# First full version: eight streamed adjacency passes with fp16 hi/lo splitting, a gated pass and per-chunk epilogues on five engines

A Trainium2 kernel in raw Bass, reviewed for correctness before it was run.

## The reference

~~~python
import numpy as np
import jax
import jax.numpy as jnp
def _softmax(x, axis=-1):
    return jax.nn.softmax(x, axis=axis)
def _gelu(x):
    return jax.nn.gelu(x, approximate=True)
def _silu(x):
    return jax.nn.silu(x)
def _sigmoid(x):
    return jax.nn.sigmoid(x)
def _layernorm(x, axis=-1, eps=1e-05):
    m = jnp.mean(x, axis=axis, keepdims=True)
    v = jnp.var(x, axis=axis, keepdims=True)
    return (x - m) / jnp.sqrt(v + eps)
def _scatter_add(tgt, idx, src, axis=0):
    return tgt.at[idx].add(src)
def _segment_sum(src, seg, n):
    return jax.ops.segment_sum(src, seg, n)
kernel_name = 'mk_adj_resnorm_d4_adj_r2_1ef789'
def setup_inputs(seed: int=0):
    np.random.seed(seed)
    _w = jnp.asarray
    def _rec_inputs():
        import jax
        import jax.numpy as jnp
        _gk = jax.random.key(seed)
        x = -0.000929 + 1 * jax.random.normal(jax.random.fold_in(_gk, 1), (4096, 128), jnp.float32)
        _a = jax.random.bernoulli(jax.random.fold_in(_gk, 2), 0.00195312, (4096, 4096))
        _a = jnp.logical_or(_a, jnp.swapaxes(_a, -1, -2))
        _a = jnp.logical_or(_a, jnp.eye(4096, dtype=bool))
        _af = _a.astype(jnp.float32)
        _af = _af * jax.random.uniform(jax.random.fold_in(_gk, 3), (4096, 4096), jnp.float32, 0.05, 0.0598829)
        adj = _af
        return (x, adj)
    x, adj = _rec_inputs()
    def _L0_gnn_setup():
        import jax, jax.numpy as jnp
        import numpy as np
        N, F_DIM, H_DIM = (4096, 128, 128)
        def _gwnn_layer(features, wavelets, wavelets_inv, W, filt):
            xw = features @ W
            spec = wavelets_inv @ xw
            spec = filt[:, None] * spec
            return wavelets @ spec
        key = jax.random.key(seed)
        ks = jax.random.split(key, 7)
        inp = {'input': jax.random.normal(ks[0], (N, F_DIM), dtype=jnp.float32), 'wavelets': jax.random.normal(ks[1], (N, N), dtype=jnp.float32) / np.sqrt(N), 'wavelets_inv': jax.random.normal(ks[2], (N, N), dtype=jnp.float32) / np.sqrt(N), 'W1': jax.random.uniform(ks[3], (F_DIM, H_DIM), dtype=jnp.float32, minval=-np.sqrt(6.0 / (F_DIM + H_DIM)), maxval=np.sqrt(6.0 / (F_DIM + H_DIM))), 'f1': jax.random.uniform(ks[4], (N,), dtype=jnp.float32, minval=0.9, maxval=1.1), 'W2': jax.random.uniform(ks[5], (H_DIM, H_DIM), dtype=jnp.float32, minval=-np.sqrt(6.0 / (H_DIM + H_DIM)), maxval=np.sqrt(6.0 / (H_DIM + H_DIM))), 'f2': jax.random.uniform(ks[6], (N,), dtype=jnp.float32, minval=0.9, maxval=1.1)}
        return inp
    _L0_gnn_all = _L0_gnn_setup()
    _L0_gnn_in = {k: v for k, v in _L0_gnn_all.items() if k in ('W1', 'f1', 'W2', 'f2')}
    del _L0_gnn_all
    def _L1_gnn_setup():
        import jax, jax.numpy as jnp
        import numpy as np
        N = 8192
        F_IN = 128
        F_OUT = 128
        key = jax.random.key(seed)
        k1, k2, k3 = jax.random.split(key, 3)
        x = jax.random.normal(k1, (N, F_IN), dtype=jnp.float32)
        adj = jax.random.uniform(k2, (N, N), dtype=jnp.float32)
        stdv = 1.0 / np.sqrt(F_OUT)
        w = jax.random.uniform(k3, (2 * F_IN, F_OUT), dtype=jnp.float32, minval=-stdv, maxval=stdv)
        return {'input': x, 'adj': adj, 'weight': w}
    _L1_gnn_all = _L1_gnn_setup()
    _L1_gnn_in = {k: v for k, v in _L1_gnn_all.items() if k in ('weight',)}
    del _L1_gnn_all
    def _L2_gnn_setup():
        import jax, jax.numpy as jnp
        import numpy as np
        import math
        N = 4096
        D_IN = 128
        H = 128
        GATE_TEMPERATURE = 1.0
        LN_EPS = 1e-05
        key = jax.random.key(seed)
        ks = jax.random.split(key, 10)
        s_msg = 1.0 / math.sqrt(D_IN)
        s_gate = 1.0 / math.sqrt(H)
        s_upd = 1.0 / math.sqrt(D_IN + H)
        return {'node_features': jax.random.normal(ks[0], (N, D_IN), dtype=jnp.float32), 'adj_matrix': jax.random.uniform(ks[1], (N, N), dtype=jnp.float32), 'recency_prior': jax.random.uniform(ks[2], (N, N), dtype=jnp.float32), 'W_msg': jax.random.uniform(ks[3], (D_IN, H), jnp.float32, -s_msg, s_msg), 'b_msg': jax.random.uniform(ks[4], (H,), jnp.float32, -s_msg, s_msg), 'W_q': jax.random.uniform(ks[5], (H, H), jnp.float32, -s_gate, s_gate), 'W_k': jax.random.uniform(ks[6], (H, H), jnp.float32, -s_gate, s_gate), 'gate_bias': jnp.float32(-1.0), 'W_upd': jax.random.uniform(ks[7], (D_IN + H, H), jnp.float32, -s_upd, s_upd), 'b_upd': jax.random.uniform(ks[8], (H,), jnp.float32, -s_upd, s_upd), 'ln_gamma': jnp.ones((H,), jnp.float32), 'ln_beta': jnp.zeros((H,), jnp.float32)}
    _L2_gnn_all = _L2_gnn_setup()
    _L2_gnn_in = {k: v for k, v in _L2_gnn_all.items() if k in ('W_msg', 'b_msg', 'W_q', 'W_k', 'gate_bias', 'W_upd', 'b_upd', 'ln_gamma', 'ln_beta')}
    del _L2_gnn_all
    def _L3_gnn_setup():
        import jax, jax.numpy as jnp
        import numpy as np
        N = 8192
        U = 128
        AVG_DEGREE = 32
        key = jax.random.key(seed)
        kx, ka, kw = jax.random.split(key, 3)
        x = jax.random.normal(kx, (N, U), dtype=jnp.float32)
        adj = (jax.random.uniform(ka, (N, N)) < AVG_DEGREE / N).astype(jnp.float32)
        W = jax.random.normal(kw, (U, U), dtype=jnp.float32) * 0.05
        b = jnp.zeros((U,), dtype=jnp.float32)
        return {'x': x, 'adj': adj, 'W': W, 'b': b}
    _L3_gnn_all = _L3_gnn_setup()
    _L3_gnn_in = {k: v for k, v in _L3_gnn_all.items() if k in ('W', 'b')}
    del _L3_gnn_all
    return {'x': x, 'adj': adj, 'L0_gnn_W1': _L0_gnn_in['W1'], 'L0_gnn_f1': _L0_gnn_in['f1'], 'L0_gnn_W2': _L0_gnn_in['W2'], 'L0_gnn_f2': _L0_gnn_in['f2'], 'L1_gnn_weight': _L1_gnn_in['weight'], 'L2_gnn_W_msg': _L2_gnn_in['W_msg'], 'L2_gnn_b_msg': _L2_gnn_in['b_msg'], 'L2_gnn_W_q': _L2_gnn_in['W_q'], 'L2_gnn_W_k': _L2_gnn_in['W_k'], 'L2_gnn_gate_bias': _L2_gnn_in['gate_bias'], 'L2_gnn_W_upd': _L2_gnn_in['W_upd'], 'L2_gnn_b_upd': _L2_gnn_in['b_upd'], 'L2_gnn_ln_gamma': _L2_gnn_in['ln_gamma'], 'L2_gnn_ln_beta': _L2_gnn_in['ln_beta'], 'L3_gnn_W': _L3_gnn_in['W'], 'L3_gnn_b': _L3_gnn_in['b']}
def reference(x, adj, L0_gnn_W1, L0_gnn_f1, L0_gnn_W2, L0_gnn_f2, L1_gnn_weight, L2_gnn_W_msg, L2_gnn_b_msg, L2_gnn_W_q, L2_gnn_W_k, L2_gnn_gate_bias, L2_gnn_W_upd, L2_gnn_b_upd, L2_gnn_ln_gamma, L2_gnn_ln_beta, L3_gnn_W, L3_gnn_b):
    import jax
    import jax.numpy as jnp
    def _L0_gnn_ref(input, wavelets, wavelets_inv, W1, f1, W2, f2):
        import jax, jax.numpy as jnp
        import numpy as np
        N, F_DIM, H_DIM = (4096, 128, 128)
        def _gwnn_layer(features, wavelets, wavelets_inv, W, filt):
            xw = features @ W
            spec = wavelets_inv @ xw
            spec = filt[:, None] * spec
            return wavelets @ spec
        h1 = jax.nn.relu(_gwnn_layer(input, wavelets, wavelets_inv, W1, f1))
        out = _gwnn_layer(h1, wavelets, wavelets_inv, W2, f2)
        return out
    def _L1_gnn_ref(input, adj, weight):
        import jax, jax.numpy as jnp
        import numpy as np
        N = 8192
        F_IN = 128
        F_OUT = 128
        support = adj @ input
        h = jnp.concatenate([input, support], axis=1)
        return h @ weight
    def _L2_gnn_ref(node_features, adj_matrix, recency_prior, W_msg, b_msg, W_q, W_k, gate_bias, W_upd, b_upd, ln_gamma, ln_beta):
        import jax, jax.numpy as jnp
        import numpy as np
        import math
        N = 4096
        D_IN = 128
        H = 128
        GATE_TEMPERATURE = 1.0
        LN_EPS = 1e-05
        messages = node_features @ W_msg + b_msg
        q = messages @ W_q
        k = messages @ W_k
        scale = math.sqrt(H) * max(GATE_TEMPERATURE, 1e-06)
        logits = q @ k.T / scale + gate_bias
        probs = jax.nn.sigmoid(logits)
        gates_masked = probs * adj_matrix * recency_prior
        aggregated = gates_masked @ messages
        updated = jnp.concatenate([node_features, aggregated], axis=1) @ W_upd + b_upd
        updated = jax.nn.relu(updated)
        mu = jnp.mean(updated, axis=-1, keepdims=True)
        var = jnp.var(updated, axis=-1, keepdims=True)
        out = (updated - mu) * jax.lax.rsqrt(var + LN_EPS) * ln_gamma + ln_beta
        return out
    def _L3_gnn_ref(x, adj, W, b):
        import jax, jax.numpy as jnp
        import numpy as np
        N = 8192
        U = 128
        AVG_DEGREE = 32
        adj = jax.lax.stop_gradient(adj)
        neigh1 = adj @ x
        x1 = jax.nn.swish(neigh1 @ W + b)
        neigh2 = adj @ x1
        x2 = jax.nn.swish(neigh2 @ W + b)
        return x2
    x = _layernorm(x + _L0_gnn_ref(x, adj, adj, L0_gnn_W1, L0_gnn_f1, L0_gnn_W2, L0_gnn_f2), axis=-1)
    x = _layernorm(x + _L1_gnn_ref(x, adj, L1_gnn_weight), axis=-1)
    x = _layernorm(x + _L2_gnn_ref(x, adj, adj, L2_gnn_W_msg, L2_gnn_b_msg, L2_gnn_W_q, L2_gnn_W_k, L2_gnn_gate_bias, L2_gnn_W_upd, L2_gnn_b_upd, L2_gnn_ln_gamma, L2_gnn_ln_beta), axis=-1)
    x = _layernorm(x + _L3_gnn_ref(x, adj, L3_gnn_W, L3_gnn_b), axis=-1)
    return x
_drawn_inputs = setup_inputs
def setup_inputs(seed=0):
    import zlib
    import numpy as np
    out = dict(_drawn_inputs(seed))
    spreads = {'L2_gnn_ln_gamma': (1.0, 0.2), 'L2_gnn_ln_beta': (0.0, 0.1), 'L3_gnn_b': (0.0, 0.1)}
    factors = {'L0_gnn_W1': 4.282,
     'L0_gnn_f1': 200.0,
     'L0_gnn_f2': 200.0,
     'L2_gnn_W_msg': 8.0,
     'L2_gnn_b_msg': 200.0,
     'L2_gnn_W_q': 38.594,
     'L2_gnn_W_k': 8.0,
     'L3_gnn_W': 3.314}
    for name, (base, spread) in spreads.items():
        noise = np.random.default_rng([zlib.crc32(name.encode()), seed]).standard_normal(out[name].shape)
        drawn = base * np.exp(spread * noise) if base else spread * noise
        out[name] = jnp.asarray(drawn.astype(out[name].dtype))
    for name, factor in factors.items():
        out[name] = (out[name] * factor).astype(out[name].dtype)
    return out
~~~

## The kernel

A first version; none has passed the check yet.

The kernel runs the four residual graph layers as eight passes over the 4096 by 4096 adjacency, streamed through a four-slot ring and split into fp16 high and low parts so that three matmuls recover near-fp32 products. Each pass works in four chunks of 1024 nodes. The epilogue of a finished chunk (evacuation, projection, layer norm, next operand) is spread over the steps of the following chunk by per-engine stage tables. Pass 6 builds its matrix on the fly from sigmoid logits and squared adjacency. Semaphore targets are computed in closed form by `nth`, so that rolled loops and unrolled passes share one numbering.

~~~python
from collections import namedtuple
from contextlib import ExitStack
import concourse.bass as bass
from concourse import mybir
P = 128
N = 4096
F = 128
NB = N // P
CH = 1024
NC = N // CH
CB = CH // P
SJ = 2
STEPS = NB // SJ
RING = 4
BANK = 512
HALVES = CH // BANK
PASSES = 8
GATED = 6
AHEAD = 2
A_EXP = 10
G_EXP = 12
Y_EXP = [3, -2, 0, -5, 5, 2, 5, 5]
Q_EXP, K_EXP = 0, 2
LN_EPS = 1e-5
NEWTON = 3
ALU = mybir.AluOpType
ACT = mybir.ActivationFunctionType
AX = mybir.AxisListType.X
F32 = mybir.dt.float32
F16 = mybir.dt.float16
PER_CHUNK = {
    "x_T": {4: 1, 5: 1},
    "rows": {0: 1, 1: 1, 2: 1, 3: 1, 4: 2, 5: 6, 6: 1, 7: 1, 8: 1},
    "zt": {p: 1 for p in range(1, 9)},
    "val": {1: 1, 3: 1, 4: 1, 5: 1, 6: 1, 7: 1, 8: 1},
    "nonlin": {6: 1, 7: 1, 8: 1},
    "swished": {7: 1, 8: 1},
    "resid": {8: 1},
    "affine": {6: 3},
    "ln": {4: 1, 5: 1, 6: 2, 8: 1},
    "yhi": {p: 1 for p in range(0, 8)},
    "ylo": {p: 1 for p in range(0, 8)},
    "msg": {5: 1},
    "qk": {5: 2},
    "xsave": {4: 1, 5: 1, 6: 1, 8: 1},
}
def nth(stage, p, ic, k=0):
    per = PER_CHUNK[stage]
    return NC * sum(n for q, n in per.items() if q < p) + per[p] * ic + k + 1
def plain_chunk(p, ic):
    return NC * (p - 1 if p < GATED else p - 2) + ic
Chunk = namedtuple("Chunk", "p ic src half buf level")
def build(nc, adj, x, xt, W1, f1, W2, f2, Wcat, W_msg, b_msg, W_q, W_k, gate_bias, W_upd, b_upd, ln_g, ln_b, W3, b3, out):
    with ExitStack() as ctx:
        def sb(name, shape, dt=F32):
            return ctx.enter_context(nc.sbuf_tensor(name, shape, dt))
        def sem(name):
            return ctx.enter_context(nc.semaphore(name))
        a_ring = sb("a_ring", [P, RING, SJ, CH])
        a_hi = sb("a_hi", [P, RING, SJ, CH], F16)
        a_lo = sb("a_lo", [P, RING, SJ, CH], F16)
        y_hi = sb("y_hi", [P, 2, N], F16)
        y_lo = sb("y_lo", [P, 2, N], F16)
        x_rows = sb("x_rows", [P, NB, F])
        x_T = sb("x_T", [P, N])
        qT_hi, qT_lo = sb("qT_hi", [P, N], F16), sb("qT_lo", [P, N], F16)
        kT_hi, kT_lo = sb("kT_hi", [P, N], F16), sb("kT_lo", [P, N], F16)
        gates = sb("gates", [P, 2, CH])
        a_sq = sb("a_sq", [P, 2, CH])
        z_T = sb("z_T", [P, CH])
        val = sb("val", [P, CB, F])
        tmp = sb("tmp", [P, CB, F])
        m_T = tmp[:, :, :].rearrange("p b f -> p (b f)")
        xn = sb("xn", [P, CB, F])
        stats = sb("stats", [P, 8, CB])
        ident = sb("ident", [P, P])
        w1, w2, w3 = sb("w1", [P, F]), sb("w2", [P, F]), sb("w3", [P, F])
        wcat, wupd = sb("wcat", [P, 2, F]), sb("wupd", [P, 2, F])
        wmsg, wq, wk = sb("wmsg", [P, F]), sb("wq", [P, F]), sb("wk", [P, F])
        f1c, f2c = sb("f1c", [P, NB]), sb("f2c", [P, NB])
        bmsg, gbias = sb("bmsg", [P, 1]), sb("gbias", [P, 1])
        bupd, gam, bet, b3r = sb("bupd", [P, F]), sb("gam", [P, F]), sb("bet", [P, F]), sb("b3r", [P, F])
        acc = ctx.enter_context(nc.psum_tensor("acc", [P, 2, CH], F32))
        logits = ctx.enter_context(nc.psum_tensor("logits", [P, CH], F32))
        rows = ctx.enter_context(nc.psum_tensor("rows", [P, CB, F], F32))
        rows_flat = rows[:, :, :].rearrange("p b f -> p (b f)")
        s_small = sem("small_loaded")
        s_xt = sem("xt_loaded")
        s_a = [sem(f"a_loaded{i}") for i in range(RING)]
        s_id0, s_id = sem("ident_zero"), sem("ident_ready")
        s_ahi, s_alo, s_mm = sem("a_hi_ready"), sem("a_lo_ready"), sem("step_multiplied")
        s_lg, s_pr, s_sq = sem("logits_ready"), sem("probs_ready"), sem("a_sq_ready")
        s_g, s_ghi, s_glo, s_gm = sem("gates_ready"), sem("g_hi_ready"), sem("g_lo_ready"), sem("gates_multiplied")
        s_rows, s_xT = sem("rows_written"), sem("x_T_saved")
        s_zt, s_val, s_nl, s_sw = sem("z_T_ready"), sem("val_ready"), sem("nonlinearity_done"), sem("swish_done")
        s_res, s_aff = sem("residual_added"), sem("affine_done")
        s_sum, s_mean, s_cen, s_sqr = sem("ln_sum"), sem("ln_mean"), sem("ln_centred"), sem("ln_squared")
        s_ss, s_var, s_rstd, s_ln = sem("ln_sum_sq"), sem("ln_var"), sem("ln_rstd"), sem("ln_done")
        s_root, s_inv, s_newton = sem("ln_root"), sem("ln_inverse"), sem("ln_newton")
        s_yhi, s_y = sem("y_hi_ready"), sem("y_ready")
        s_msg, s_qkhi, s_qk = sem("m_T_ready"), sem("qk_hi_ready"), sem("qk_ready")
        s_xs, s_out = sem("x_saved"), sem("out_stored")
        small = [(x_rows[:, :, :], x), (w1[:], W1), (w2[:], W2), (w3[:], W3), (wmsg[:], W_msg), (wq[:], W_q),
                 (wk[:], W_k), (wcat[:, :, :], Wcat.rearrange("(t k) n -> k t n", t=2)),
                 (wupd[:, :, :], W_upd.rearrange("(t k) n -> k t n", t=2)), (f1c[:], f1), (f2c[:], f2),
                 (bmsg[:], b_msg.rearrange("(k a) -> k a", a=1)), (gbias[:], gate_bias.partition_broadcast(P)),
                 (bupd[:], b_upd.partition_broadcast(P)), (gam[:], ln_g.partition_broadcast(P)),
                 (bet[:], ln_b.partition_broadcast(P)), (b3r[:], b3.partition_broadcast(P))]
        SMALL = 16 * len(small)
        def blk(t, b):
            return t[:, b * P:(b + 1) * P]
        def over_blocks(v):
            return v[:, :].unsqueeze(1).to_broadcast([P, CB, F])
        def over_features(v):
            return v.unsqueeze(2).to_broadcast([P, CB, F])
        def x_chunk(ic):
            return x_rows[:, bass.ds(ic * CB, CB), :]
        def schedule(eng, plain, gated, stages, lead, gated_lead):
            def stream(at, ended):
                first = gated_lead if at.p == GATED else lead
                step = gated if at.p == GATED else plain
                for jp in range(STEPS):
                    epilogue = [(op, ended) for op in (stages(ended.p).get(jp - first, []) if ended else [])]
                    if step:
                        step(at, jp, epilogue)
                    else:
                        run(epilogue)
            def static(p, ic):
                return Chunk(p, ic, ic, ic % 2, (p - 1) % 2, p - 1)
            stream(static(1, 0), None)
            for p in range(1, PASSES + 1):
                if p in (GATED - 1, GATED, PASSES):
                    for ic in range(1, NC):
                        stream(static(p, ic), static(p, ic - 1))
                    if p < PASSES:
                        stream(static(p + 1, 0), static(p, NC - 1))
                elif plain or stages(p):
                    with eng.Fori(0, NC // 2) as r:
                        buf = (p - 1) % 2
                        even, odd = Chunk(p, 2 * r, None, 0, buf, p - 1), Chunk(p, 2 * r + 1, 2 * r + 1, 1, buf, p - 1)
                        after = Chunk(p, 2 * r + 2, 2 - 2 * r, 0, 1 - r if buf else r, p - 1 + r)
                        stream(odd, even)
                        stream(after, odd)
            for tau in sorted(stages(PASSES)):
                run([(op, static(PASSES, NC - 1)) for op in stages(PASSES)[tau]])
        def after_gated(at):
            return at.p == GATED + 1 and isinstance(at.ic, int) and at.ic == 0
        def run(epilogue):
            for op, ended in epilogue:
                op(ended)
        block = ctx.enter_context(nc.Block())
        @block.sync
        def _(sp):
            sp.dma_start(x_T[:, :], xt).then_inc(s_xt, 16)
            def load(at, jp):
                sp.dma_start(a_ring[:, jp % RING, :, :],
                             adj[bass.ds(at.src, 1), jp].rearrange("o p s c -> (o p) s c")
                             ).then_inc(s_a[jp % RING], 16)
            def plain(at, jp, epilogue):
                n = STEPS * plain_chunk(at.p, at.ic) + jp
                if after_gated(at) and jp < RING:
                    sp.wait_ge(s_sq, NB * NC - SJ * RING + SJ * (jp + 1))
                elif not (isinstance(n, int) and n < RING):
                    sp.wait_ge(s_alo, n - RING + 1)
                load(at, jp)
                run(epilogue)
            def gated(at, jp, epilogue):
                n = STEPS * at.ic + jp
                if n < RING:
                    sp.wait_ge(s_alo, STEPS * plain_chunk(GATED - 1, NC) + jp - RING + 1)
                else:
                    sp.wait_ge(s_sq, SJ * (n - RING + 1))
                load(at, jp)
                run(epilogue)
            def store(ended):
                p, ic = ended.p, ended.ic
                sp.wait_ge(s_xs, nth("xsave", p, ic))
                sp.dma_start(out[:, ic * CB:(ic + 1) * CB, :], x_rows[:, ic * CB:(ic + 1) * CB, :]).then_inc(s_out, 16)
            schedule(sp, plain, gated, lambda p: {12: [store]} if p == PASSES else {}, 3, 1)
            sp.wait_ge(s_out, 16 * NC)
        @block.tensor
        def _(pe):
            def write_rows(products):
                products().then_inc(s_rows, 1)
            def transposes(source):
                def go():
                    for b in range(CB):
                        last = pe.transpose(rows[:, b, :], source(b), ident[:, :])
                    return last
                return go
            def by_node(*terms):
                def go():
                    for b in range(CB):
                        for t, (left, right) in enumerate(terms):
                            last = pe.matmul(rows[:, b, :], left(b), right, start=(t == 0), stop=(t == len(terms) - 1))
                    return last
                return go
            def by_feature(weight, right):
                def go():
                    for h in range(HALVES):
                        last = pe.matmul(rows_flat[:, h * BANK:(h + 1) * BANK], weight, right[:, h * BANK:(h + 1) * BANK],
                                         start=True, stop=True)
                    return last
                return go
            def project(ended):
                p, ic = ended.p, ended.ic
                pe.wait_ge(s_zt, nth("zt", p, ic))
                z = lambda b: blk(z_T, b)
                xT = lambda b: blk(x_T, ic * CB + b)
                terms = {1: transposes(z), 3: transposes(z), 4: transposes(z), 2: by_node((z, w2[:])),
                         7: by_node((z, w3[:])), 8: by_node((z, w3[:]))}
                if p == 5:
                    terms[5] = by_node((xT, wcat[:, 0, :]), (z, wcat[:, 1, :]))
                if p == 6:
                    terms[6] = by_node((xT, wupd[:, 0, :]), (z, wupd[:, 1, :]))
                write_rows(terms[p])
            def x_transposes(ended):
                p, ic = ended.p, ended.ic
                pe.wait_ge(s_ln, nth("ln", p, ic))
                write_rows(transposes(lambda b: xn[:, b, :]))
            def messages(ended):
                p, ic = ended.p, ended.ic
                pe.wait_ge(s_xT, nth("x_T", p, ic))
                write_rows(by_feature(wmsg[:], x_T[:, ic * CH:(ic + 1) * CH]))
            def queries(ended):
                p, ic = ended.p, ended.ic
                pe.wait_ge(s_msg, nth("msg", p, ic))
                write_rows(by_feature(wq[:], m_T))
            def keys(ended):
                p, ic = ended.p, ended.ic
                pe.wait_ge(s_qk, nth("qk", p, ic, 0))
                write_rows(by_feature(wk[:], m_T))
            def message_rows(ended):
                p, ic = ended.p, ended.ic
                pe.wait_ge(s_qk, nth("qk", p, ic, 1))
                write_rows(transposes(lambda b: blk(m_T, b)))
            def stages(p):
                s = {1: [project]}
                if p == 4:
                    s[4] = [x_transposes]
                if p == 5:
                    s.update({4: [x_transposes], 5: [messages], 6: [queries], 7: [keys], 8: [message_rows]})
                return s
            def product(at, jp, s):
                j = jp * SJ + s
                for t, (y, a) in enumerate([(y_hi, a_hi), (y_hi, a_lo), (y_lo, a_hi)]):
                    for h in range(HALVES):
                        mm = pe.matmul(acc[:, at.half, h * BANK:(h + 1) * BANK],
                                       y[:, bass.ds(at.buf, 1), j * P:(j + 1) * P].rearrange("p o f -> p (o f)"),
                                       a[:, jp % RING, s, h * BANK:(h + 1) * BANK],
                                       start=(j == 0 and t == 0), stop=(j == NB - 1 and t == 2))
                return mm
            def chunk_start(at, jp):
                g = NC * (at.p - 1) + at.ic
                if jp == 0 and not (isinstance(g, int) and g < 2):
                    pe.wait_ge(s_zt, g - 1)
                if jp % (CB // SJ) == 0:
                    pe.wait_ge(s_y, NC * at.level + jp // (CB // SJ) + 1)
            def plain(at, jp, epilogue):
                run(epilogue)
                chunk_start(at, jp)
                n = STEPS * plain_chunk(at.p, at.ic) + jp
                pe.wait_ge(s_ahi, n + 1)
                pe.wait_ge(s_alo, n + 1)
                for s in range(SJ):
                    mm = product(at, jp, s)
                mm.then_inc(s_mm, 1)
            def logit(u):
                ic, j = divmod(u, NB)
                if u >= 1:
                    pe.wait_ge(s_pr, u)
                if ic == 0 and j % CB == 0:
                    pe.wait_ge(s_qk, nth("qk", 5, j // CB, 1))
                terms = [(kT_hi, qT_hi), (kT_hi, qT_lo), (kT_lo, qT_hi)]
                for t, (k, q) in enumerate(terms):
                    for h in range(HALVES):
                        mm = pe.matmul(logits[:, h * BANK:(h + 1) * BANK], blk(k, j),
                                       q[:, ic * CH + h * BANK:ic * CH + (h + 1) * BANK], start=(t == 0), stop=(t == 2))
                mm.then_inc(s_lg, 1)
            def gated(at, jp, epilogue):
                run(epilogue)
                if at.ic == 0 and jp == 0:
                    for u in range(AHEAD):
                        logit(u)
                for s in range(SJ):
                    u = NB * at.ic + jp * SJ + s
                    if u + AHEAD < NB * NC:
                        logit(u + AHEAD)
                    if s == 0:
                        chunk_start(at, jp)
                    pe.wait_ge(s_ghi, u + 1)
                    pe.wait_ge(s_glo, u + 1)
                    product(at, jp, s).then_inc(s_gm, 1)
            pe.wait_ge(s_id, 1)
            pe.wait_ge(s_small, SMALL)
            pe.wait_ge(s_xt, 16)
            for ic in range(NC):
                if ic >= 1:
                    pe.wait_ge(s_y, ic)
                write_rows(by_node((lambda b: blk(x_T, ic * CB + b), w1[:])))
            schedule(pe, plain, gated, stages, 0, 0)
        @block.scalar
        def _(act):
            for dst, src in small:
                act.dma_start(dst, src).then_inc(s_small, 16)
            def y_slice(buf, p, ic):
                return buf[:, p % 2, bass.ds(ic * CH, CH)]
            def evacuate(ended):
                p, ic = ended.p, ended.ic
                g = NC * (p - 1) + ic
                if p == GATED:
                    act.wait_ge(s_gm, NB * (ic + 1))
                else:
                    act.wait_ge(s_mm, STEPS * (plain_chunk(p, ic) + 1))
                if p < PASSES or ic == 0:
                    act.wait_ge(s_y, NC + g)
                else:
                    act.wait_ge(s_xs, nth("xsave", p, ic) - 1)
                if p in (5, 6):
                    act.wait_ge(s_xs, nth("xsave", p, ic) - 1)
                if p in (7,):
                    act.wait_ge(s_xs, nth("xsave", GATED, NC - 1))
                scale = 2.0 ** -((G_EXP if p == GATED else A_EXP) + Y_EXP[p - 1])
                act.activation(z_T[:, :], acc[:, ended.half, :], ACT.Relu if p == 2 else ACT.Copy,
                               scale=scale).then_inc(s_zt, 1)
            def y_high(ended):
                p, ic = ended.p, ended.ic
                if p in (0, 2, 5):
                    act.wait_ge(s_rows, nth("rows", p, ic, PER_CHUNK["rows"][p] - 1))
                    src = rows_flat
                elif p in (1, 3):
                    act.wait_ge(s_val, nth("val", p, ic))
                    src = val[:, :, :].rearrange("p b f -> p (b f)")
                elif p == 7:
                    act.wait_ge(s_sw, nth("swished", p, ic))
                    src = val[:, :, :].rearrange("p b f -> p (b f)")
                else:
                    act.wait_ge(s_ln, nth("ln", p, ic, PER_CHUNK["ln"][p] - 1))
                    src = xn[:, :, :].rearrange("p b f -> p (b f)")
                act.activation(y_slice(y_hi, p, ic), src, ACT.Copy, scale=2.0 ** Y_EXP[p]).then_inc(s_yhi, 1)
            def square(k):
                def go(ended):
                    p, ic = ended.p, ended.ic
                    act.wait_ge(s_cen, nth("ln", p, ic, k))
                    act.activation(tmp[:, :, :], val[:, :, :], ACT.Square).then_inc(s_sqr, 1)
                return go
            def root(k):
                def go(ended):
                    act.wait_ge(s_var, nth("ln", ended.p, ended.ic, k))
                    act.activation(stats[:, 4, :], stats[:, 3, :], ACT.Sqrt).then_inc(s_root, 1)
                return go
            def save_x_T(ended):
                p, ic = ended.p, ended.ic
                act.wait_ge(s_rows, nth("rows", p, ic, 1))
                act.activation(x_T[:, bass.ds(ic * CH, CH)], rows_flat, ACT.Copy).then_inc(s_xT, 1)
            def save_m_T(ended):
                p, ic = ended.p, ended.ic
                act.wait_ge(s_rows, nth("rows", p, ic, 2))
                act.activation(m_T, rows_flat, ACT.Identity, bias=bmsg[:, 0:1]).then_inc(s_msg, 1)
            def qk_high(k, dst, exp):
                def go(ended):
                    p, ic = ended.p, ended.ic
                    act.wait_ge(s_rows, nth("rows", p, ic, 3 + k))
                    act.activation(dst[:, ic * CH:(ic + 1) * CH], rows_flat, ACT.Copy,
                                   scale=2.0 ** exp).then_inc(s_qkhi, 1)
                return go
            def relu(ended):
                p, ic = ended.p, ended.ic
                act.wait_ge(s_val, nth("val", p, ic))
                act.activation(val[:, :, :], val[:, :, :], ACT.Relu).then_inc(s_nl, 1)
            def sigmoid(ended):
                p, ic = ended.p, ended.ic
                act.wait_ge(s_val, nth("val", p, ic))
                act.activation(tmp[:, :, :], val[:, :, :], ACT.Sigmoid).then_inc(s_nl, 1)
            def stages(p):
                return {
                    1: {0: [evacuate], 2: [y_high]}, 3: {0: [evacuate], 2: [y_high]}, 2: {0: [evacuate], 2: [y_high]},
                    4: {0: [evacuate], 2: [square(0), root(0)], 4: [save_x_T, y_high]},
                    5: {0: [evacuate], 2: [square(0), root(0)], 4: [save_x_T], 5: [save_m_T], 6: [qk_high(0, qT_hi, Q_EXP)],
                        7: [qk_high(1, kT_hi, K_EXP)], 8: [y_high]},
                    6: {0: [evacuate], 2: [relu], 3: [square(0), root(0)], 6: [square(1), root(1)], 8: [y_high]},
                    7: {0: [evacuate], 2: [sigmoid], 3: [y_high]},
                    8: {0: [evacuate], 2: [sigmoid], 4: [square(0), root(0)]},
                }[p]
            def plain(at, jp, epilogue):
                p, ic = at.p, at.ic
                g = NC * (p - 1) + ic
                n = STEPS * plain_chunk(p, ic) + jp
                act.wait_ge(s_a[jp % RING], 16 * ((STEPS // RING) * g + jp // RING + 1))
                if after_gated(at) and jp < RING:
                    act.wait_ge(s_gm, NB * NC - SJ * RING + SJ * (jp + 1))
                elif not (isinstance(n, int) and n < RING):
                    act.wait_ge(s_mm, n - RING + 1)
                act.activation(a_hi[:, jp % RING, :, :], a_ring[:, jp % RING, :, :], ACT.Copy,
                               scale=2.0 ** A_EXP).then_inc(s_ahi, 1)
                run(epilogue)
            def gated(at, jp, epilogue):
                p, ic = at.p, at.ic
                def gate_high(u):
                    act.wait_ge(s_g, u + 1)
                    if u < SJ * RING:
                        act.wait_ge(s_mm, STEPS * plain_chunk(GATED - 1, NC) - RING + u // SJ + 1)
                    else:
                        act.wait_ge(s_gm, u - SJ * RING + 1)
                    act.activation(a_hi[:, (u // SJ) % RING, u % SJ, :], gates[:, u % 2, :], ACT.Copy).then_inc(s_ghi, 1)
                for s in range(SJ):
                    u = NB * ic + jp * SJ + s
                    act.wait_ge(s_lg, u + 1)
                    if u >= 2:
                        act.wait_ge(s_glo, u - 1)
                    act.activation(gates[:, u % 2, :], logits[:, :], ACT.Sigmoid, bias=gbias[:, 0:1],
                                   scale=2.0 ** -(Q_EXP + K_EXP) * F ** -0.5).then_inc(s_pr, 1)
                    if u >= 1:
                        gate_high(u - 1)
                    if u == NB * NC - 1:
                        gate_high(u)
                run(epilogue)
            act.wait_ge(s_small, SMALL)
            for ic in range(NC):
                y_high(Chunk(0, ic, None, 0, 0, 0))
            schedule(act, plain, gated, stages, 3, 1)
        @block.vector
        def _(dve):
            def y_low(ended):
                p, ic = ended.p, ended.ic
                dve.wait_ge(s_yhi, nth("yhi", p, ic))
                hi = y_hi[:, p % 2, bass.ds(ic * CH, CH)]
                lo = y_lo[:, p % 2, bass.ds(ic * CH, CH)]
                if p in (0, 2, 5):
                    src = rows_flat
                elif p in (1, 3, 7):
                    src = val[:, :, :].rearrange("p b f -> p (b f)")
                else:
                    src = xn[:, :, :].rearrange("p b f -> p (b f)")
                op = dve.scalar_tensor_tensor(out=lo, in0=src, scalar=2.0 ** Y_EXP[p], in1=hi, op0=ALU.mult,
                                              op1=ALU.subtract)
                op.then_inc(s_y, 1)
            def values(ended):
                p, ic = ended.p, ended.ic
                dve.wait_ge(s_rows, nth("rows", p, ic))
                right, op = {
                    1: lambda: (over_features(f1c[:, bass.ds(ic * CB, CB)]), ALU.mult),
                    3: lambda: (over_features(f2c[:, bass.ds(ic * CB, CB)]), ALU.mult),
                    4: lambda: (x_chunk(ic), ALU.add), 5: lambda: (x_chunk(ic), ALU.add),
                    6: lambda: (over_blocks(bupd), ALU.add), 7: lambda: (over_blocks(b3r), ALU.add),
                    8: lambda: (over_blocks(b3r), ALU.add)}[p]()
                ins = dve.tensor_tensor(val[:, :, :], rows[:, :, :], right, op)
                ins.then_inc(s_val, 1)
            def swish(ended):
                p, ic = ended.p, ended.ic
                dve.wait_ge(s_nl, nth("nonlin", p, ic))
                dve.tensor_tensor(val[:, :, :], val[:, :, :], tmp[:, :, :], ALU.mult).then_inc(s_sw, 1)
            def residual(ended):
                p, ic = ended.p, ended.ic
                dve.wait_ge(s_sw, nth("swished", p, ic))
                dve.tensor_tensor(val[:, :, :], val[:, :, :], x_chunk(ic), ALU.add).then_inc(s_res, 1)
            def ln_mean(k, ready, ready_stage, kk=0):
                def go(ended):
                    p, ic = ended.p, ended.ic
                    n = nth("ln", p, ic, k)
                    dve.wait_ge(ready, nth(ready_stage, p, ic, kk))
                    dve.tensor_reduce(stats[:, 0, :], val[:, :, :], AX, ALU.add).then_inc(s_sum, 1)
                    dve.wait_ge(s_sum, n)
                    dve.tensor_scalar(stats[:, 1, :], stats[:, 0, :], 1.0 / F, None, ALU.mult).then_inc(s_mean, 1)
                return go
            def ln_rstd(k):
                def go(ended):
                    p, ic = ended.p, ended.ic
                    n = nth("ln", p, ic, k)
                    dve.wait_ge(s_sqr, n)
                    dve.tensor_reduce(stats[:, 2, :], tmp[:, :, :], AX, ALU.add).then_inc(s_ss, 1)
                    dve.wait_ge(s_ss, n)
                    dve.tensor_scalar(stats[:, 3, :], stats[:, 2, :], 1.0 / F, LN_EPS, ALU.mult, ALU.add).then_inc(s_var, 1)
                    dve.wait_ge(s_root, n)
                    dve.reciprocal(stats[:, 5, :], stats[:, 4, :]).then_inc(s_inv, 1)
                    dve.wait_ge(s_inv, n)
                    dve.tensor_tensor(stats[:, 6, :], stats[:, 5, :], stats[:, 5, :], ALU.mult).then_inc(s_newton, 1)
                    dve.wait_ge(s_newton, NEWTON * (n - 1) + 1)
                    dve.tensor_tensor(stats[:, 6, :], stats[:, 6, :], stats[:, 3, :], ALU.mult).then_inc(s_newton, 1)
                    dve.wait_ge(s_newton, NEWTON * (n - 1) + 2)
                    dve.tensor_scalar(stats[:, 6, :], stats[:, 6, :], -0.5, 1.5, ALU.mult, ALU.add).then_inc(s_newton, 1)
                    dve.wait_ge(s_newton, NEWTON * n)
                    dve.tensor_tensor(stats[:, 7, :], stats[:, 5, :], stats[:, 6, :], ALU.mult).then_inc(s_rstd, 1)
                return go
            def qk_low(k, hi, lo, exp):
                def go(ended):
                    p, ic = ended.p, ended.ic
                    dve.wait_ge(s_qkhi, nth("qk", p, ic, k))
                    ins = dve.scalar_tensor_tensor(out=lo[:, ic * CH:(ic + 1) * CH], in0=rows_flat, scalar=2.0 ** exp,
                                                   in1=hi[:, ic * CH:(ic + 1) * CH], op0=ALU.mult, op1=ALU.subtract)
                    ins.then_inc(s_qk, 1)
                return go
            def stages(p):
                return {
                    1: {1: [values], 2: [y_low]}, 3: {1: [values], 2: [y_low]}, 2: {2: [y_low]},
                    4: {1: [values, ln_mean(0, s_val, "val")], 2: [ln_rstd(0)], 4: [y_low]},
                    5: {1: [values, ln_mean(0, s_val, "val")], 2: [ln_rstd(0)], 6: [qk_low(0, qT_hi, qT_lo, Q_EXP)], 7: [qk_low(1, kT_hi, kT_lo, K_EXP)], 8: [y_low]},
                    6: {1: [values], 2: [ln_mean(0, s_nl, "nonlin")], 2: [ln_rstd(0)],
                        5: [ln_mean(1, s_aff, "affine", 2)], 7: [ln_rstd(1)], 8: [y_low]},
                    7: {1: [values], 2: [swish], 3: [y_low]},
                    8: {1: [values], 2: [swish], 3: [residual, ln_mean(0, s_res, "resid")], 5: [ln_rstd(0)]},
                }[p]
            def plain(at, jp, epilogue):
                p, ic = at.p, at.ic
                dve.wait_ge(s_ahi, STEPS * plain_chunk(p, ic) + jp + 1)
                dve.scalar_tensor_tensor(out=a_lo[:, jp % RING, :, :].rearrange("p s c -> p (s c)"),
                                         in0=a_ring[:, jp % RING, :, :].rearrange("p s c -> p (s c)"), scalar=2.0 ** A_EXP,
                                         in1=a_hi[:, jp % RING, :, :].rearrange("p s c -> p (s c)"), op0=ALU.mult,
                                         op1=ALU.subtract).then_inc(s_alo, 1)
                run(epilogue)
            def gated(at, jp, epilogue):
                p, ic = at.p, at.ic
                def gate_low(u):
                    dve.wait_ge(s_ghi, u + 1)
                    dve.tensor_tensor(a_lo[:, (u // SJ) % RING, u % SJ, :], gates[:, u % 2, :],
                                      a_hi[:, (u // SJ) % RING, u % SJ, :], ALU.subtract).then_inc(s_glo, 1)
                for s in range(SJ):
                    u = NB * ic + jp * SJ + s
                    dve.wait_ge(s_pr, u + 1)
                    dve.wait_ge(s_sq, u + 1)
                    dve.scalar_tensor_tensor(out=gates[:, u % 2, :], in0=gates[:, u % 2, :], scalar=2.0 ** G_EXP,
                                             in1=a_sq[:, u % 2, :], op0=ALU.mult, op1=ALU.mult).then_inc(s_g, 1)
                    if u >= 1:
                        gate_low(u - 1)
                    if u == NB * NC - 1:
                        gate_low(u)
                run(epilogue)
            dve.wait_ge(s_small, SMALL)
            for ic in range(NC):
                y_low(Chunk(0, ic, None, 0, 0, 0))
            schedule(dve, plain, gated, stages, 3, 1)
        @block.gpsimd
        def _(pool):
            pool.memset(ident[:, :], 0.0).then_inc(s_id0, 1)
            pool.wait_ge(s_id0, 1)
            pool.affine_select(out=ident[:, :], in_=ident[:, :], compare_op=ALU.not_equal, fill=1.0, base=0,
                               pattern=[[-1, P]], channel_multiplier=1).then_inc(s_id, 1)
            def centre(k):
                def go(ended):
                    p, ic = ended.p, ended.ic
                    pool.wait_ge(s_mean, nth("ln", p, ic, k))
                    pool.tensor_tensor(val[:, :, :], val[:, :, :], over_features(stats[:, 1, :]),
                                       ALU.subtract).then_inc(s_cen, 1)
                return go
            def normalise(k):
                def go(ended):
                    p, ic = ended.p, ended.ic
                    pool.wait_ge(s_rstd, nth("ln", p, ic, k))
                    pool.tensor_tensor(xn[:, :, :], val[:, :, :], over_features(stats[:, 7, :]),
                                       ALU.mult).then_inc(s_ln, 1)
                return go
            def save_x(ended):
                p, ic = ended.p, ended.ic
                pool.wait_ge(s_ln, nth("ln", p, ic, PER_CHUNK["ln"][p] - 1))
                pool.tensor_copy(x_chunk(ic), xn[:, :, :]).then_inc(s_xs, 1)
            def affine(ended):
                p, ic = ended.p, ended.ic
                pool.wait_ge(s_ln, nth("ln", p, ic, 0))
                pool.tensor_tensor(xn[:, :, :], xn[:, :, :], over_blocks(gam), ALU.mult).then_inc(s_aff, 1)
                pool.wait_ge(s_aff, nth("affine", p, ic, 0))
                pool.tensor_tensor(xn[:, :, :], xn[:, :, :], over_blocks(bet), ALU.add).then_inc(s_aff, 1)
                pool.wait_ge(s_aff, nth("affine", p, ic, 1))
                pool.tensor_tensor(val[:, :, :], xn[:, :, :], x_chunk(ic), ALU.add).then_inc(s_aff, 1)
            def stages(p):
                return {
                    4: {2: [centre(0)], 3: [normalise(0), save_x]},
                    5: {2: [centre(0)], 3: [normalise(0), save_x]},
                    6: {2: [centre(0)], 4: [normalise(0), affine], 6: [centre(1)], 7: [normalise(1), save_x]},
                    8: {3: [centre(0)], 5: [normalise(0), save_x]},
                }.get(p, {})
            def gated(at, jp, epilogue):
                p, ic = at.p, at.ic
                for s in range(SJ):
                    u = NB * ic + jp * SJ + s
                    if s == 0:
                        pool.wait_ge(s_a[jp % RING], 16 * ((STEPS // RING) * (NC * (p - 1) + ic) + jp // RING + 1))
                    if u >= 2:
                        pool.wait_ge(s_g, u - 1)
                    pool.tensor_tensor(a_sq[:, u % 2, :], a_ring[:, jp % RING, s, :], a_ring[:, jp % RING, s, :],
                                       ALU.mult).then_inc(s_sq, 1)
                run(epilogue)
            pool.wait_ge(s_small, SMALL)
            schedule(pool, None, gated, stages, 3, 1)
def kernel(**inputs):
    import numpy as np
    import concourse.bacc as bacc
    from concourse.bass_utils import run_bass_kernel_spmd
    def columns(v):
        return np.ascontiguousarray(v.reshape(NB, P).T)
    adj = np.asarray(inputs["adj"])
    x = np.asarray(inputs["x"])
    laid_out = {
        "adj": np.ascontiguousarray(adj.reshape(NC, CH, STEPS, SJ, P).transpose(0, 2, 4, 3, 1)),
        "x": np.ascontiguousarray(x.reshape(NB, P, F).transpose(1, 0, 2)),
        "xt": np.ascontiguousarray(x.T),
        "W1": np.asarray(inputs["L0_gnn_W1"]), "f1": columns(np.asarray(inputs["L0_gnn_f1"])),
        "W2": np.asarray(inputs["L0_gnn_W2"]), "f2": columns(np.asarray(inputs["L0_gnn_f2"])),
        "Wcat": np.asarray(inputs["L1_gnn_weight"]),
        "W_msg": np.asarray(inputs["L2_gnn_W_msg"]), "b_msg": np.asarray(inputs["L2_gnn_b_msg"]),
        "W_q": np.asarray(inputs["L2_gnn_W_q"]), "W_k": np.asarray(inputs["L2_gnn_W_k"]),
        "gate_bias": np.asarray(inputs["L2_gnn_gate_bias"]).reshape(1),
        "W_upd": np.asarray(inputs["L2_gnn_W_upd"]), "b_upd": np.asarray(inputs["L2_gnn_b_upd"]),
        "ln_g": np.asarray(inputs["L2_gnn_ln_gamma"]), "ln_b": np.asarray(inputs["L2_gnn_ln_beta"]),
        "W3": np.asarray(inputs["L3_gnn_W"]), "b3": np.asarray(inputs["L3_gnn_b"]),
    }
    nc = bacc.Bacc("TRN2", target_bir_lowering=False, num_devices=1)
    arrays, args = {}, {}
    for name, a in laid_out.items():
        arrays[f"{name}_dram"] = a
        args[name] = nc.dram_tensor(f"{name}_dram", a.shape, mybir.dt.from_np(a.dtype), kind="ExternalInput").ap()
    args["out"] = nc.dram_tensor("out_dram", (P, NB, F), F32, kind="ExternalOutput").ap()
    build(nc, **args)
    r = run_bass_kernel_spmd(nc, [arrays], core_ids=[0])
    return np.ascontiguousarray(r.results[0]["out_dram"].transpose(1, 0, 2)).reshape(N, F)
~~~

## The check

The check is the build for the chip, then a run in the instruction-level simulator with its race detector on. The run must end, and the outputs must be finite and agree with the reference within bounds. The ways it can end:

A. it passes
B. a data race: two accesses to the same memory (SBUF, PSUM or DRAM) that nothing orders, a PSUM bank conflict among them
C. a semaphore race: a wait that different increments can meet, or an increment or clear that is not ordered with a wait and can change what the wait sees
D. deadlock or hang: instructions wait on each other for ever, whether the build finds the cycle, the simulator stops, or the run times out
E. NaN or inf turns up in an output or on the way
F. wrong values: finite, but they differ from the reference by more than the check allows
G. a read of memory that was never written or still holds another tile's data, or an access out of bounds
H. the build refuses the kernel: no space, an operand or instruction that the hardware rules do not allow, or a check of the builder such as low-precision accumulation
I. the chip stops the program with an error

## The review, before the run

**Space.** The large SBUF tensors take 192 KiB per partition and the weights, biases and statistics about 8 KiB more. That is 200 KiB, under the roughly 208 KiB the Trainium skill's SBUF page leaves usable. PSUM is `acc` 8 KiB, `logits` 4 KiB and `rows` 4 KiB, exactly eight banks.

**Adjacency ring, plain passes.** SP waits `s_alo >= n - RING + 1`, after both ACT and DVE have read the slot. ACT waits `s_mm >= n - RING + 1` before rewriting `a_hi`. DVE's write of `a_lo` follows through `s_ahi`. Each `s_a[i]` has one DMA in flight. Safe.

**`acc`.** Halves alternate. PE waits `s_zt >= g - 1`, the evacuation of chunk g-2. `start` falls once per bank per chunk. Safe.

**`rows`, `z_T`, `val`.** `evacuate` waits `s_y >= NC + g`, so the previous chunk's `y_low` has finished before `z_T` and `rows` are reused. In pass 5 the six writes of `rows` are separated by `s_ln`, `s_xT`, `s_msg` and the two `s_qk` counts. ACT and DVE reads of `rows` are ordered by `s_yhi` or `s_qkhi`. `m_T` aliases `tmp`, and the next `square` comes after the next projection. Safe.

**`y_hi`, `y_lo`.** They are double-buffered by level. The consumer waits `NC * at.level + jp // 4 + 1`, and in the rolled loops `after` carries the right level, buffer and source for r = 0 and 1. Safe.

**Gated pass, first chunk.** `gates` is guarded by `s_glo >= u - 1`, `a_sq` by `s_g >= u - 1`, `logits` by `s_pr >= u`, and `a_hi` by `s_mm` 317 to 320 and then `s_gm`. The pass-5 chunk-3 epilogue interleaved here also advances. Keys at PE step 7 need logits up to u = 15, already issued. `logit(24)` at step 11 needs `s_qk` from step 8. No cycle and no race found.

**Stage tables, layer-norm counts.** This place deserves the least trust. In the vector engine's table, pass 6 reads `6: {1: [values], 2: [ln_mean(0, s_nl, "nonlin")], 2: [ln_rstd(0)], ...`. The key 2 appears twice in one dict literal. Python keeps the last value, so `ln_mean(0, ...)` is silently dropped and never emitted for pass 6. ACT has `square(0)` at stage 3, which suggests that `ln_rstd(0)` was meant for stage 3.

The counts follow from this:
- `s_mean` is incremented only by `ln_mean`: four times in pass 4 and four in pass 5, so it stands at 8.
- For chunk 0 of pass 6, `nth("ln", 6, 0, 0)` is 4*(1+1)+0+0+1 = 9.
- GpSimd's `centre(0)` waits `s_mean >= 9`.
- ACT's `square(0)` waits `s_cen >= 9`, which only `centre(0)` can supply.
- DVE's `ln_rstd(0)` waits `s_sqr >= 9`, which only that `square(0)` can supply.

The next source of `s_mean` in DVE program order is `ln_mean(1)` at stage 5. It sits behind `ln_rstd(0)` in DVE program order and also needs `s_aff` from GpSimd, which is parked in `centre(0)`. The wait is circular.

DVE stops during chunk 1 of pass 6 at jp = 3. GpSimd stops at jp = 3 and ACT at jp = 4. PE then starves on `s_glo`, and SP on `s_sq`. Nothing reaches `out`.

**Other checks.** The Newton counts `NEWTON * (n - 1) + 1`, `+ 2` and `NEWTON * n` match three increments per norm. Every compute semaphore has one incrementing engine, and `s_small` is only waited at its full total. The estimated fp16 ranges for y, q and k stay far below 65504. Numerics after pass 6 do not matter while the program cannot get there. A remaining build risk is an unusual call signature or a register expression such as `2 - 2 * r`.

Chances: A 1%, B 3%, C 1%, D 90%, E 1%, F 1%, G 1%, H 2%, I 0%.

Forecast: D

## The result

The version deadlocked.

~~~text
DeadlockException: Deadlock detected!
simulate(): machine quiescent with 38 timeline(s) still parked — deadlock:
  core 0 I-11601: parked on SemWait { wait: SyncWait { sync_type: semaphore, id: 116, ant_name: Some("g_lo_ready"), wait_mode: sem_ge_imm, wait_value: Some(40), wait_reg: None }, receive_overhead_ns: 8 }
  core 0 I-11603: parked on DeviceAcquire { device: Engine { engine: Activation, component: WAIT_STAGE }, role: OTHER, parts: DeviceParts { mask: 65535, mode: 0 } }
  core 0 I-1324: parked on SemWait { wait: SyncWait { sync_type: semaphore, id: 113, ant_name: Some("a_sq_ready"), wait_mode: sem_ge_imm, wait_value: Some(42), wait_reg: None }, receive_overhead_ns: 0 }
  core 0 I-13913: parked on SemWait { wait: SyncWait { sync_type: semaphore, id: 129, ant_name: Some("ln_squared"), wait_mode: sem_ge_imm, wait_value: Some(9), wait_reg: None }, receive_overhead_ns: 7 }
  core 0 I-13915: parked on DeviceAcquire { device: Engine { engine: DVE, component: WAIT_STAGE }, role: OTHER, parts: DeviceParts { mask: 65535, mode: 0 } }
  core 0 I-13917: parked on DeviceAcquire { device: Engine { engine: DVE, component: WAIT_STAGE }, role: OTHER, parts: DeviceParts { mask: 65535, mode: 0 } }
  core 0 I-13919: parked on DeviceAcquire { device: Engine { engine: DVE, component: WAIT_STAGE }, role: OTHER, parts: DeviceParts { mask: 65535, mode: 0 } }
  core 0 I-13921: parked on DeviceAcquire { device: Engine { engine: DVE, component: WAIT_STAGE }, role: OTHER, parts: DeviceParts { mask: 65535, mode: 0 } }
  core 0 I-13923: parked on DeviceAcquire { device: Engine { engine: DVE, component: WAIT_STAGE }, role: OTHER, parts: DeviceParts { mask: 65535, mode: 0 } }
  core 0 I-13925: parked on DeviceAcquire { device: Engine { engine: DVE, component: WAIT_STAGE }, role: OTHER, parts: DeviceParts { mask: 65535, mode: 0 } }
  core 0 I-13927: parked on DeviceAcquire { device: Engine { engine: DVE, component: WAIT_STAGE }, role: OTHER, parts: DeviceParts { mask: 65535, mode: 0 } }
  core 0 I-15083: parked on SemWait { wait: SyncWait { sync_type: semaphore, id: 127, ant_name: Some("ln_mean"), wait_mode: sem_ge_imm, wait_value: Some(9), wait_reg: None }, receive_overhead_ns: 35 }
  core 0 I-15085: parked on DeviceAcquire { device: Engine { engine: Pool, component: WAIT_STAGE }, role: OTHER, parts: DeviceParts { mask: 65535, mode: 0 } }
  core 0 I-6915: parked on DeviceAcquire { device: Engine { engine: PE, component: WAIT_STAGE }, role: OTHER, parts: DeviceParts { mask: 65535, mode: 0 } }
[cut]
~~~

## The repair

A later version passed the same check. Against the failing version:

~~~diff
--- before.py
+++ after.py
@@ -375,12 +375,12 @@
             def stages(p):
                 return {
                     1: {0: [evacuate], 2: [y_high]}, 3: {0: [evacuate], 2: [y_high]}, 2: {0: [evacuate], 2: [y_high]},
-                    4: {0: [evacuate], 2: [square(0), root(0)], 4: [save_x_T, y_high]},
-                    5: {0: [evacuate], 2: [square(0), root(0)], 4: [save_x_T], 5: [save_m_T], 6: [qk_high(0, qT_hi, Q_EXP)],
+                    4: {0: [evacuate], 2: [square(0)], 3: [root(0)], 4: [save_x_T, y_high]},
+                    5: {0: [evacuate], 2: [square(0)], 3: [root(0)], 4: [save_x_T], 5: [save_m_T], 6: [qk_high(0, qT_hi, Q_EXP)],
                         7: [qk_high(1, kT_hi, K_EXP)], 8: [y_high]},
-                    6: {0: [evacuate], 2: [relu], 3: [square(0), root(0)], 6: [square(1), root(1)], 8: [y_high]},
+                    6: {0: [evacuate], 2: [relu], 3: [square(0)], 4: [root(0)], 6: [square(1)], 7: [root(1)], 8: [y_high]},
                     7: {0: [evacuate], 2: [sigmoid], 3: [y_high]},
-                    8: {0: [evacuate], 2: [sigmoid], 4: [square(0), root(0)]},
+                    8: {0: [evacuate], 2: [sigmoid], 4: [square(0)], 5: [root(0)]},
                 }[p]
             def plain(at, jp, epilogue):
                 p, ic = at.p, at.ic
@@ -463,7 +463,7 @@
                     dve.wait_ge(s_sum, n)
                     dve.tensor_scalar(stats[:, 1, :], stats[:, 0, :], 1.0 / F, None, ALU.mult).then_inc(s_mean, 1)
                 return go
-            def ln_rstd(k):
+            def ln_var(k):
                 def go(ended):
                     p, ic = ended.p, ended.ic
                     n = nth("ln", p, ic, k)
@@ -471,6 +471,10 @@
                     dve.tensor_reduce(stats[:, 2, :], tmp[:, :, :], AX, ALU.add).then_inc(s_ss, 1)
                     dve.wait_ge(s_ss, n)
                     dve.tensor_scalar(stats[:, 3, :], stats[:, 2, :], 1.0 / F, LN_EPS, ALU.mult, ALU.add).then_inc(s_var, 1)
+                return go
+            def ln_rstd(k):
+                def go(ended):
+                    n = nth("ln", ended.p, ended.ic, k)
                     dve.wait_ge(s_root, n)
                     dve.reciprocal(stats[:, 5, :], stats[:, 4, :]).then_inc(s_inv, 1)
                     dve.wait_ge(s_inv, n)
@@ -493,12 +497,14 @@
             def stages(p):
                 return {
                     1: {1: [values], 2: [y_low]}, 3: {1: [values], 2: [y_low]}, 2: {2: [y_low]},
-                    4: {1: [values, ln_mean(0, s_val, "val")], 2: [ln_rstd(0)], 4: [y_low]},
-                    5: {1: [values, ln_mean(0, s_val, "val")], 2: [ln_rstd(0)], 6: [qk_low(0, qT_hi, qT_lo, Q_EXP)], 7: [qk_low(1, kT_hi, kT_lo, K_EXP)], 8: [y_low]},
-                    6: {1: [values], 2: [ln_mean(0, s_nl, "nonlin")], 2: [ln_rstd(0)],
-                        5: [ln_mean(1, s_aff, "affine", 2)], 7: [ln_rstd(1)], 8: [y_low]},
+                    4: {1: [values, ln_mean(0, s_val, "val")], 2: [ln_var(0)], 3: [ln_rstd(0)], 4: [y_low]},
+                    5: {1: [values, ln_mean(0, s_val, "val")], 2: [ln_var(0)], 3: [ln_rstd(0)],
+                        6: [qk_low(0, qT_hi, qT_lo, Q_EXP)], 7: [qk_low(1, kT_hi, kT_lo, K_EXP)], 8: [y_low]},
+                    6: {1: [values], 2: [ln_mean(0, s_nl, "nonlin")], 3: [ln_var(0)], 4: [ln_rstd(0)],
+                        5: [ln_mean(1, s_aff, "affine", 2)], 6: [ln_var(1)], 7: [ln_rstd(1)], 8: [y_low]},
                     7: {1: [values], 2: [swish], 3: [y_low]},
-                    8: {1: [values], 2: [swish], 3: [residual, ln_mean(0, s_res, "resid")], 5: [ln_rstd(0)]},
+                    8: {1: [values], 2: [swish], 3: [residual, ln_mean(0, s_res, "resid")], 4: [ln_var(0)],
+                        5: [ln_rstd(0)]},
                 }[p]
             def plain(at, jp, epilogue):
                 p, ic = at.p, at.ic
~~~

## Which parts matter

Each of these was run through the same check:

- only the part of the repair at lines 378 to 383 (from `4: {0: [evacuate], 2: [square(0), root(0)], 4: [save_x_T, y_high]},`) of the failing version: deadlocked, as before
- only the part of the repair at lines 474 to 474 (from `dve.wait_ge(s_root, n)`) of the failing version: deadlocked, as before
- the repair without its part at lines 378 to 383 (from `4: {0: [evacuate], 2: [square(0), root(0)], 4: [save_x_T, y_high]},`) of the failing version: passed the check
- the repair without its part at lines 496 to 501 (from `4: {1: [values, ln_mean(0, s_val, "val")], 2: [ln_rstd(0)], 4: [y_low]`) of the failing version: deadlocked, as before

## Why

**The fault.** In the vector engine's table, pass 6 reads `6: {1: [values], 2: [ln_mean(0, s_nl, "nonlin")], 2: [ln_rstd(0)],`. A Python dict literal keeps the last value of a repeated key, so `ln_mean(0, ...)` is never emitted for pass 6. What remains, `ln_rstd(0)`, runs at stage 2, one stage before ACT's `square(0)`.

**Order of events.** Pass 6, chunk 0 finishes and its epilogue runs during chunk 1 with lead 1, so stage 2 falls at jp = 3 (u = 38 and 39).

In code order, the engines stand as follows:
- **SP** loads step n = 16 + jp and waits `s_sq >= SJ * (n - RING + 1)`.
- **PE** at u = 39 waits `s_glo >= 40`.
- **ACT** at jp = 4, u = 41, waits `s_glo >= u - 1`, which is 40. This comes before the `square(0)` in that step's epilogue.
- **DVE** has run `gate_low` up to u = 38, so `s_glo` is 39. Its jp = 3 epilogue then enters `ln_rstd(0)` and waits `s_sqr >= 9`. `gate_low(39)` stands later, in jp = 4.
- **GpSimd** has squared up to u = 39, so `s_sq` is 40. Its jp = 3 epilogue enters `centre(0)` and waits `s_mean >= 9`.

`nth("ln", 6, 0, 0)` is 9, but passes 4 and 5 raised `s_mean` only to 8. So GpSimd waits on an increment that nobody emits before DVE's parked point. DVE waits on ACT's square, and ACT waits on DVE's `gate_low(39)`.

The message agrees: `ln_mean` at 9, `ln_squared` at 9, `g_lo_ready` at 40, and `a_sq_ready` at 42, which is SP at n = 24 with `s_sq` at 40.

**A second cause in the same line.** Merging the two entries at stage 2 would restore the mean, but the DVE–ACT circle above would remain: `ln_rstd(0)` at jp = 3 still waits for a square behind ACT's `s_glo >= 40`. Not run.

**Two further circles of the same kind, not run.**
- In pass 6, ACT has `6: [square(1), root(1)]` and DVE has `7: [ln_rstd(1)]`. ACT's `root(1)` at jp = 7 waits for `s_var`, raised by DVE in the jp = 8 epilogue. DVE's jp = 8 first needs `s_pr` from ACT's jp = 8.
- In pass 8, ACT's stage 4 holds `root(0)` and DVE's stage 5 holds `ln_rstd(0)`. DVE first waits for `s_ahi` of the next step, which ACT issues only after `root(0)`.

So curing the duplicate key alone should only move the hang.

**What the repair does.** It splits `ln_rstd` into `ln_var`, which raises `s_var`, and `ln_rstd`, which waits for `s_root`. The new DVE table gives `ln_mean(0)` its own key 2. It places every `ln_var` in the stage of the matching `square`, and `ln_rstd` one stage later. This removes all the circles above; it is a real cure.

The runs decide which parts matter. Without the DVE table (lines 496 to 501) the kernel deadlocks. Without the ACT table (lines 378 to 383) it passes, so moving `root` one stage later on ACT is not needed once the DVE table is mended. The ACT part alone deadlocks, and so does the part at line 474 alone.

**What is not settled.** No run isolates the duplicate key from the stage offsets. "Deadlocked, as before" does not show where those partial versions stopped. Without the DVE table, the split leaves no stage that raises `s_var`, so that run may stop earlier, for another reason.

## On a chip

The fault would hang the chip as well: the waits are real semaphore waits in the program, and `s_mean` can never reach 9. The Trainium skill's page on debugging hangs names an unsatisfiable set of semaphore waits as a usual cause of kernel hangs, and an execute that outlives its limit fails with `NRT_TIMEOUT` or, when an overflow bit is set, status 1204.

## The review in hindsight

The review was right. The deciding step was reading the stage tables as Python, "The key 2 appears twice in one dict literal", and then counting `s_mean` to 8 against `nth("ln", 6, 0, 0)` = 9. Its stopping points, jp = 3 for DVE and GpSimd and jp = 4 for ACT, match the message.

Two gaps remain. The circle it drew through ACT's `square(0)` waiting for `s_cen >= 9` holds by itself, but ACT parks earlier in jp = 4, on `s_glo >= 40` at u = 41. Counting `gate_low` to 39 would have shown this, and would also have shown that `ln_rstd(0)` at stage 2 hangs even with the mean restored.

It also stopped at the first hang. Comparing ACT's `6: [square(1), root(1)]` with DVE's `7: [ln_rstd(1)]`, and ACT's stage 4 with DVE's stage 5 in pass 8, shows that ACT would wait in one step for a DVE increment due a step later. By code order those would hang next (not run).

## What to carry to other kernels

In a stage table written as a dict literal, check each inner dict for repeated keys: a dropped entry is silent, and counting the increments of its semaphore against the closed-form waits exposes it. Then lay the tables of all engines side by side. An operation that waits, inside a step, for a producer placed in a later step of another engine hangs if that engine, to reach that step, needs an increment that the waiter's own main stream makes only after the wait.
